# Two-layer relational graph convolution over sorted edges, with node-wise normalisation

A Trainium2 kernel in raw Bass, and a series of changes to it. Each change is traced through the code, then its result is given.

The kernel sorts the edge lists, builds edge, slot and degree tables, and then runs stages such as `sum_edges`, `convolve_nodes`, `relate_messages` and `finish_nodes`, each written as one block per engine. Most of their blocks walk groups of up to `J` = 3 tiles of 128 rows with `sweep`, whose middle part is a hardware loop unrolled `NB` = 4 times, and `s.at(d)` names the group d places ahead of the current step. In `sum_edges` the gpsimd queue gathers rows through `index`, the vector engine builds the selection matrices `S` and `Q`, the tensor engine forms running segment sums in `psT`, and the scalar engine copies them to `T`. Buffers rotate over four slots by `g.par` or two by `g.side`. Within a stage, hand-written semaphores order the engines: 1 per compute step counted, 16 per DMA, with one DMA semaphore per slot.

## The inputs

The reference program's inputs, by name, type and shape:

~~~text
x: float32 [50000, 256]
src: int32 [25000]
dst: int32 [25000]
edge_type_8: int32 [25000]
L0_gnn_W: float32 [256, 256]
L0_gnn_b: float32 [256]
L0_gnn_gamma: float32 [256]
L0_gnn_beta: float32 [256]
L1_gnn_weight: float32 [8, 256, 256]
L1_gnn_gamma: float32 [256]
L1_gnn_beta: float32 [256]
~~~

## The kernel

This version passes the check below. Parts that the changes do not touch are left out, as marked.

~~~python
from contextlib import ExitStack
import concourse.bass as bass
from concourse import mybir
F32 = mybir.dt.float32
BF16 = mybir.dt.bfloat16
I32 = mybir.dt.int32
ALU = mybir.AluOpType
ACT = mybir.ActivationFunctionType
P = 128
J = 3
NB = 4
RELS = 8
EPS = 1e-5
EARLY = 4
NOWHERE = 1.0e6
class Plan:
    def __init__(self, rows):
        self.rows = rows
        self.full_tiles, self.tail = divmod(rows, P)
        assert self.full_tiles % J == 0
        self.full_groups = self.full_tiles // J
        self.groups = self.full_groups + (self.tail > 0)
# ... lines 23 to 35 left out
    def at(self, d):
        return Group(self.plan, self.loop, self.r + d)
# ... lines 38 to 49 left out
    def col(self, table, j, n=None):
        n = self.n if n is None else n
        if isinstance(self.number, int):
            return table[0:n, self.number * J + j:self.number * J + j + 1]
        return table[0:n, bass.ds(self.number * J + j, 1)]
    def tile(self, j):
        return self.number * J + (j + 1)
    def loads(self, each=1):
        return self.half * (16 * J * each) + 16 * self.tiles * each
def sweep(eng, plan, start, lo, hi, end, step):
    turns = max(0, (hi - lo) // NB)
    for r in range(start, lo if turns else end):
        step(Group(plan, 0, r))
    if turns:
        with eng.Fori(0, turns) as i:
            for u in range(NB):
                step(Group(plan, i, lo + u))
        for r in range(lo + NB * turns, end):
            step(Group(plan, 0, r))
# ... lines 69 to 71 left out
def wait(eng, sem, value):
    if isinstance(value, int) and value <= 0:
        return
    eng.wait_ge(sem, value)
class Ctx:
# ... lines 77 to 84 left out
    def sb(self, name, shape, dt=F32):
        return self.stack.enter_context(self.nc.sbuf_tensor(f"{self.name}_{name}", shape, dt))
    def ps(self, name, shape):
        return self.stack.enter_context(self.nc.psum_tensor(f"{self.name}_{name}", shape, F32))
    def sem(self, name):
        self.used.append(self.stack.enter_context(self.nc.semaphore(f"{self.name}_{name}")))
        return self.used[-1]
# ... lines 92 to 102 left out
class Chain:
    def __init__(self, eng, sem, base=0):
        self.eng, self.sem, self.base, self.n = eng, sem, base, 0
    def __call__(self, ins):
        self.n += 1
        ins.then_inc(self.sem, 1)
        self.eng.wait_ge(self.sem, self.base + self.n)
def gather(pool, out, table, index, limit):
    return pool.indirect_dma_start(
        out=out, out_offset=None, in_=table[:, :],
        in_offset=bass.IndirectOffsetOnAxis(ap=index, axis=0), bounds_check=limit, oob_is_err=False)
class Scatter:
    def __init__(self, c, k, first):
        self.k, self.first = k, first
        self.pair = c.sb("slot_pair", [P, 2, J, 2], I32)
        self.s_put = c.pool_sems("scattered", 2)
        self.s_copied, self.s_gate = c.sem("pair_copied"), c.sem("scatter_gate")
    def put(self, pool, limit, group, b, half, tiles=J):
        at = (group + self.first) * J
        span = slice(at, at + tiles) if isinstance(at, int) else bass.ds(at, tiles)
        wait(pool, self.s_put[b], half * (16 * J))
        pool.sem_inc(self.s_gate, 1)
        pool.tensor_copy(self.pair[:, b, 0:tiles, 0], self.k.src_i[:, span]).then_inc(self.s_copied, 1)
        pool.tensor_copy(self.pair[:, b, 0:tiles, 1], self.k.slot_at[:, span]).then_inc(self.s_copied, 1)
        pool.wait_ge(self.s_copied, 2 * group + 2)
        pool.sem_inc(self.s_gate, 1)
        for j in range(tiles):
            pool.indirect_dma_start(
# ... lines 131 to 133 left out
                oob_is_err=False).then_inc(self.s_put[b], 16)
    def landed(self, eng, groups, tail=0):
        for b in range(2):
            tiles = sum(J for e in range(b, groups, 2)) + (tail if groups % 2 == b else 0)
            wait(eng, self.s_put[b], 16 * tiles)
def stage_indices(nc, dve, g, index, table, s_gate, s_idx):
    if g.exists:
        dve.sem_inc(s_gate, 1)
        nc.vector.tensor_copy(index[0:g.n, g.par, 0:g.tiles], g.cols(table)).then_inc(s_idx, 1)
def order_edges(nc, k, src, dst, rel):
    E = k.E
    C = -(-E // P)
    DIGIT = 3
    BINS = 1 << DIGIT
    PASSES = -(-k.N.bit_length() // DIGIT)
    OWN = 11 + 4 * BINS
    rows_dram = nc.dram_tensor("sort_rows", (P * C, 4), I32, kind="Internal").ap()
    with Ctx(nc, "oe", k.whole) as c:
# ... lines 152 to 175 left out
        loads = sum((n // C > 0) + (n % C > 0) for _, _, n in lists)
        def parts(a, first, n, kind):
            full, rest = divmod(n, C)
            pairs = [(a[first:first + full * C].rearrange("(r i) -> r i", i=C), raw[0:full, kind, :])] if full else []
            if rest:
                pairs.append((a[first + full * C:first + n].rearrange("(r i) -> r i", r=1),
                              raw[full:full + 1, kind, 0:rest]))
            return pairs
        @block.sync
        def _(sp):
            for dram, there in k.const_loads:
                sp.dma_start(there, dram).then_inc(s_const, 16)
            sp.wait_ge(s_pad, 4)
            for kind, (a, first, n) in enumerate(lists):
                for there, here in parts(a, first, n, kind):
                    sp.dma_start(here, there).then_inc(s_raw, 16)
            for a, copy in ((src, k.src_list), (dst, k.dst_list), (rel, k.rel_list)):
                sp.dma_start(copy, a).then_inc(s_copied, 16)
            for dram, there in k.weight_loads:
                sp.dma_start(there, dram).then_inc(k.s_weights, 16)
            sp.wait_ge(s_copied, 48)
            sp.wait_ge(s_flag, 1)
            out_of_order = sp.value_load(flag[0:1, 0:1], min_val=0, max_val=P * C)
            with sp.If(out_of_order > 0):
                sp.wait_ge(s_made, 1)
                sp.dma_start(rows_dram.rearrange("(p t) f -> p t f", p=P), rows[:, :, :]).then_inc(s_listed, 16)
                with sp.Fori(0, PASSES + 1) as i:
                    sp.wait_ge(s_whole, i + 1)
                    sp.dma_start(rows[:, :, :], rows_dram.rearrange("(p t) f -> p t f", p=P)).then_inc(s_loaded, 16)
                sp.wait_ge(s_split, 1)
                for kind, a in ((1, k.dst_list), (2, k.src_list), (3, k.rel_list)):
                    for there, here in parts(a, 0, E, kind):
                        sp.dma_start(there, here).then_inc(s_out, 16)
                sp.wait_ge(s_out, 16 * 3 * ((E // C > 0) + (E % C > 0)))
            sp.wait_ge(s_const, 16 * len(k.const_loads))
        @block.gpsimd
        def _(pool):
# ... lines 213 to 237 left out
        def _(dve):
            V = nc.vector
            dve.wait_ge(s_raw, 16 * loads)
            V.tensor_tensor(late[:, :], raw[:, 1, :], raw[:, 0, :], ALU.is_gt).then_inc(s_late, 1)
            dve.wait_ge(s_late, 1)
# ... lines 243 to 282 left out
        def _(pe):
            pe.wait_ge(s_late, 2)
            pe.wait_ge(s_const, 16 * len(k.const_loads))
            nc.tensor.matmul(ps[:, 0:1], k.ones[:, :], unsorted[:, :], start=True, stop=True).then_inc(s_sum, 1)
            pe.wait_ge(s_flag, 1)
            out_of_order = pe.value_load(flag[0:1, 0:1], min_val=0, max_val=P * C)
            with pe.If(out_of_order > 0):
                with pe.Fori(0, PASSES) as i:
                    pe.wait_ge(s_total, i + 1)
                    nc.tensor.matmul(ps[:, 0:BINS], k.below[:, :], total[:, :], start=True, stop=True)
                    nc.tensor.matmul(ps[:, BINS:2 * BINS], k.ones[:, :], total[:, :], start=True,
                                     stop=True).then_inc(s_before, 1)
def edge_tables(nc, k, src, dst, rel):
    E, ET, BT = k.E, k.edges.tiles, k.slots.tiles
    with Ctx(nc, "et", k.whole) as c:
# ... lines 298 to 325 left out
        def _(sp):
            sp.wait_ge(s_pad, 4)
            for kind, (a, first, n) in enumerate(lists):
                full, rest = divmod(n, P)
                for ch in range(chunks):
                    rows = min(full - ch * P, P)
                    if rows > 0:
                        at = first + ch * P * P
                        sp.dma_start(raw[0:rows, kind, ch, :],
                                     a[at:at + rows * P].rearrange("(r i) -> r i", i=P)).then_inc(s_rows, 16)
                if rest:
                    at = first + full * P
                    sp.dma_start(raw[full % P:full % P + 1, kind, full // P, 0:rest],
                                 a[at:at + rest].rearrange("(r i) -> r i", r=1)).then_inc(s_rows, 16)
            sp.wait_ge(s_zero, 1)
            sp.dma_start(k.slot_src_dram.rearrange("(p t) o -> p (t o)", p=P), k.slot_src[:, :]).then_inc(s_back, 16)
            sp.wait_ge(s_back, 16)
            sp.wait_ge(k.s_weights, 16 * len(k.weight_loads))
        @block.gpsimd
        def _(pool):
            for kind, fill in enumerate((0, k.N, k.N, RELS)):
                pool.memset(raw[:, kind, :, :], fill).then_inc(s_pad, 1)
            pool.memset(k.ones_b[:, :], 1.0)
            pool.memset(k.eps[:, :], EPS)
            pool.memset(k.slot_src[:, :], 0).then_inc(s_zero, 1)
        @block.vector
        def _(dve):
            own = Chain(dve, s_own)
            own(nc.vector.memset(zeros[:, :], 0.0))
            dve.wait_ge(s_rows, 16 * loads)
            own(nc.vector.tensor_copy(rawf[:, :, :, :], raw[:, :, :, :]))
            nc.vector.tensor_tensor(rawf[:, 2, :, :], rawf[:, 1, :, :], rawf[:, 2, :, :],
# ... lines 358 to 413 left out
        def _(pe):
            pe.wait_ge(s_rowf, 1)
            for kind in range(4):
                for ch in range(chunks):
                    w = min(ET - ch * P, P)
                    last = nc.tensor.transpose(ps[:, kind * chunks + ch, 0:w], rawf[0:w, kind, ch, :],
                                               k.ident[0:w, 0:w])
            last.then_inc(s_turned, 1)
            pe.wait_ge(s_total, 1)
            nc.tensor.matmul(ps_count[:, 0:RELS], k.below[:, :], total[:, :], start=True, stop=True)
            nc.tensor.matmul(ps_count[:, RELS:2 * RELS], k.ones[:, :], total[:, :], start=True,
                             stop=True).then_inc(s_before, 1)
def degree_tables(nc, k):
    ET, NT = k.edges.tiles, k.node_cols
    HOT = 4
    with Ctx(nc, "dt", k.whole) as c:
# ... lines 430 to 448 left out
        def each_tile(eng, step):
# ... lines 450 to 455 left out
            for t in range(HOT * (turns + 1), ET):
                step(t, t % HOT)
        def column(table, t):
            return table[:, t:t + 1] if isinstance(t, int) else table[:, bass.ds(t, 1)]
        @block.vector
        def _(dve):
            def step(t, b):
                wait(dve, s_counted, t - HOT + 1)
                nc.vector.tensor_scalar(hot_low[:, b, :], iota_low[:, :], column(k.dst_low, t), None, ALU.is_equal)
                nc.vector.tensor_scalar(hot_high[:, b, :], iota_high[:, :], column(k.dst_high, t), None,
                                        ALU.is_equal).then_inc(s_hot, 1)
# ... lines 467 to 489 left out
            for ch in range(-(-NT // P)):
                w = min(NT - ch * P, P)
                dve.wait_ge(s_turn, -(-NT // P))
                nc.vector.tensor_copy(turned[0:w, ch, :], ps_turn[0:w, ch, :]).then_inc(s_copied, 1)
        @block.gpsimd
        def _(pool):
            last_slot = pool.to_reg(k.slot_src_dram.shape[0] - 1)
            for g in range(2):
                slots.put(pool, last_slot, g, g, 0)
            if early > 2:
                with pool.Fori(0, early // 2 - 1) as i:
                    for u in range(2):
                        slots.put(pool, last_slot, 2 * i + 2 + u, u, i + 1)
            slots.landed(pool, early)
        @block.scalar
        def _(act):
            act.wait_ge(s_hist, 1)
            nc.scalar.activation(tmp[:, 1, :], tmp[:, 0, :], ACT.Sqrt).then_inc(s_root, 1)
        @block.tensor
        def _(pe):
            def step(t, b):
                pe.wait_ge(s_hot, t + 1)
                nc.tensor.matmul(ps_hist[:, 0:NT], hot_low[:, b, :], hot_high[:, b, :],
                                 start=isinstance(t, int) and t == 0,
                                 stop=isinstance(t, int) and t == ET - 1).then_inc(s_counted, 1)
            each_tile(pe, step)
            pe.wait_ge(s_hist, 1)
            nc.tensor.matmul(ps_sum[:, 0, 0:NT], k.ones[:, :], hist[:, :], start=True, stop=True)
            nc.tensor.matmul(ps_sum[:, 1, 0:NT], k.upto[:, :], hist[:, :], start=True, stop=True).then_inc(s_sums, 1)
            pe.wait_ge(s_dinv, 1)
            for ch in range(-(-NT // P)):
                w = min(NT - ch * P, P)
                nc.tensor.transpose(ps_turn[0:w, ch, :], k.dinv[:, ch * P:ch * P + w],
                                    k.ident[:, :]).then_inc(s_turn, 1)
        @block.sync
        def _(sp):
            n = -(-NT // P)
            for ch in range(n):
                w = min(NT - ch * P, P)
                sp.wait_ge(s_copied, ch + 1)
                sp.dma_start(k.dinv_dram[ch * P * P:ch * P * P + w * P, :].rearrange("(r i) o -> r (i o)", i=P),
                             turned[0:w, ch, :]).then_inc(s_out, 16)
            sp.wait_ge(s_out, 16 * n)
def sum_edges(nc, k, layer, dst):
    plan, D = k.edges, k.D
    first = layer == 0
    W = D if first else 2 * D
    with Ctx(nc, f"se{layer}", k.whole) as c:
        index = c.sb("index", [P, NB, J], I32)
        X = c.sb("X", [P, NB, J, D]) if first else None
        H = c.sb("H", [P, NB, J, D])
        dv = c.sb("dv", [P, NB, J])
        dst_row = c.sb("dst_row", [P, NB, J * P], I32)
        S = c.sb("S", [P, NB, J, P])
        Q = c.sb("Q", [P, NB, J, P])
        T = c.sb("T", [P, NB, J, W])
# ... lines 546 to 554 left out
        block = c.block()
        lo, full = NB + 1, plan.full_groups
        @block.gpsimd
        def _(pool):
            table = k.x_dram if first else k.msg_dram
            limit = pool.to_reg(table.shape[0] - 1)
            nodes = pool.to_reg(k.dinv_dram.shape[0] - 1)
            def step(g):
                if first:
                    wait(pool, s_H, g.number - NB + 1)
                else:
                    wait(pool, s_mm, (g.number - NB + 1) * J)
                pool.wait_ge(s_idx, g.number + 1)
                pool.sem_inc(s_gate, 1)
                for j in range(g.tiles):
                    at = index[0:g.n, g.par, j:j + 1]
                    gather(pool, (X if first else H)[0:g.n, g.par, j, :], table, at, limit)\
                        .then_inc(s_gx[g.par], 16)
                    if first:
                        gather(pool, dv[0:g.n, g.par, j:j + 1], k.dinv_dram, at, nodes)\
                            .then_inc(s_gd[g.par], 16)
            sweep(pool, plan, 0, lo, full, plan.groups, step)
        @block.sync
        def _(sp):
            def step(s):
                g = s.at(4)
                if g.exists:
                    wait(sp, s_S, g.number - NB + 1)
                    n = g.tiles * g.n
                    if isinstance(g.number, int):
                        part = dst[g.number * J * P:g.number * J * P + n]
                    else:
                        part = dst[bass.ds(g.number * (J * P), n)]
                    sp.dma_start(dst_row[:, g.par, 0:n], part.partition_broadcast(P)).then_inc(s_dr[g.par], 16)
                g = s
                if g.exists:
                    sp.wait_ge(s_T, g.tile(g.tiles - 1))
                    sp.dma_start(g.rows(k.sums_dram), T[0:g.n, g.par, 0:g.tiles, 0:D]).then_inc(s_st[g.par], 16)
            sweep(sp, plan, -4, lo, full - 4, plan.groups, step)
            all_stored(sp, s_st, plan)
        @block.vector
        def _(dve):
            if not first:
                nc.vector.memset(k.total[:, :, :], 0.0).then_inc(s_zero, 1)
                dve.wait_ge(s_zero, 1)
            table = k.src_i if first else k.slot_i
            for r in range(NB):
                stage_indices(nc, dve, Group(plan, 0, r), index, table, s_gate, s_idx)
            def step(s):
                if not first and s.at(1).exists:
                    dve.wait_ge(s_gx[s.at(1).par], s.at(1).loads())
                    stage_indices(nc, dve, s.at(1 + NB), index, table, s_gate, s_idx)
                g = s.at(2)
                if g.exists:
                    n, q, w = g.n, g.par, g.tiles
                    wait(dve, s_mm, (g.number - NB + 1) * J)
                    dve.wait_ge(s_dr[q], 16 * g.half + 16)
                    for j in range(w):
                        row = dst_row[:, q, j * P:j * P + n]
                        nc.vector.tensor_scalar(S[0:n, q, j, 0:n], row[0:n, :], g.col(k.dst_f, j), None, ALU.is_equal)
                        last = nc.vector.tensor_scalar(Q[:, q, j, 0:n], row,
                                                       g.col(k.dst_before, j, P), None, ALU.is_equal)
                    last.then_inc(s_S, 1)
                    if first:
                        dve.wait_ge(s_gx[q], g.loads())
                        dve.wait_ge(s_gd[q], g.loads())
                        stage_indices(nc, dve, g.at(NB), index, table, s_gate, s_idx)
                        for j in range(w):
                            last = nc.vector.bn_stats(bn[0:n, g.side, j, :], X[0:n, q, j, :])
                        last.then_inc(s_stats, 1)
                        dve.wait_ge(s_stats, g.number + 1)
                        dve.sem_inc(s_gate, 1)
                        for j in range(w):
                            last = nc.vector.bn_aggr(mv[0:n, q, j, :], bn[0:n, g.side, j, :])
                        last.then_inc(s_var, 1)
                g = s.at(1)
                if g.exists and first:
                    n, q, w = g.n, g.par, g.tiles
                    dve.wait_ge(s_root, g.number + 1)
                    nc.vector.reciprocal(small[0:n, q, 1, 0:w], small[0:n, q, 0, 0:w]).then_inc(s_own, 1)
                    dve.wait_ge(s_own, 2 * g.number + 1)
                    nc.vector.tensor_tensor(small[0:n, q, 1, 0:w], small[0:n, q, 1, 0:w],
                                            dv[0:n, q, 0:w], ALU.mult).then_inc(s_own, 1)
                    dve.wait_ge(s_own, 2 * g.number + 2)
                    nc.vector.scalar_tensor_tensor(small[0:n, q, 2, 0:w], mv[0:n, q, 0:w, 0], -1.0,
                                                   small[0:n, q, 1, 0:w], ALU.mult, ALU.mult).then_inc(s_scale, 1)
                g = s.at(-2)
                if g.exists and not first:
                    n, q = g.n, g.par
                    dve.wait_ge(s_sq, g.tile(g.tiles - 1))
                    wait(dve, s_add, g.number)
                    for j in range(g.tiles):
                        last = nc.vector.scalar_tensor_tensor(k.total[0:n, j, :], T[0:n, q, j, :], g.col(k.last_f, j),
                                                              k.total[0:n, j, :], ALU.mult, ALU.add)
                    last.then_inc(s_add, 1)
            sweep(dve, plan, -2, lo, full - 2 - NB, plan.groups + 2, step)
        @block.scalar
        def _(act):
            def step(s):
                g = s
                if g.exists and first:
                    n, q = g.n, g.par
                    act.wait_ge(s_scale, g.number + 1)
                    wait(act, s_mm, (g.number - NB + 1) * J)
                    for j in range(g.tiles):
                        last = nc.scalar.activation(H[0:n, q, j, :], X[0:n, q, j, :], ACT.Relu,
                                                    bias=small[0:n, q, 2, j:j + 1], scale=small[0:n, q, 1, j:j + 1])
                    last.then_inc(s_H, 1)
                g, h = s.at(-1), s.at(-2)
                if g.exists:
                    wait(act, s_st[g.par], 16 * g.half)
                    if not first:
                        wait(act, s_add, g.number - NB + 1)
                for j in range(J):
                    if g.exists and j < g.tiles:
                        act.wait_ge(s_mm, g.tile(j))
                        nc.scalar.activation(T[0:g.n, g.par, j, 0:D], psT[g.side][j][0:g.n, 0:D],
                                             ACT.Copy).then_inc(s_T, 1)
                    if h.exists and not first and j < h.tiles:
                        act.wait_ge(s_T, h.tile(j))
                        nc.scalar.activation(T[0:h.n, h.par, j, D:2 * D], T[0:h.n, h.par, j, 0:D],
                                             ACT.Square).then_inc(s_sq, 1)
                g = s.at(2)
                if g.exists and first:
                    act.wait_ge(s_var, g.number + 1)
                    nc.scalar.activation(small[0:g.n, g.par, 0, 0:g.tiles], mv[0:g.n, g.par, 0:g.tiles, 1],
                                         ACT.Sqrt, bias=k.eps[0:g.n, :]).then_inc(s_root, 1)
            sweep(act, plan, -2, lo, full - 2, plan.groups + 2, step)
        @block.tensor
        def _(pe):
            def own_sum(g, j):
                if j >= g.tiles:
                    return
                if j == 0:
                    if first:
                        pe.wait_ge(s_H, g.number + 1)
                    else:
                        pe.wait_ge(s_gx[g.par], g.loads())
                    pe.wait_ge(s_S, g.number + 1)
                wait(pe, s_T, (g.number - 2) * J + j + 1)
                begin = isinstance(g.number, int) and g.number == 0 and j == 0
                ins = nc.tensor.matmul(psT[g.side][j][0:g.n, 0:D], S[0:g.n, g.par, j, 0:g.n], H[0:g.n, g.par, j, :],
                                       start=True, stop=begin)
                if begin:
                    ins.then_inc(s_mm, 1)
            def step(s):
                for j in range(J):
                    if s.exists and j < s.tiles and not (isinstance(s.number, int) and s.number == 0 and j == 0):
                        q = s.par
                        pe.wait_ge(s_T, s.tile(j) - 1)
                        pq, pj = (q, j - 1) if j else ((q - 1) % NB, J - 1)
                        nc.tensor.matmul(psT[s.side][j][0:s.n, 0:D], Q[:, q, j, 0:s.n], T[:, pq, pj, 0:D],
                                         start=False, stop=True).then_inc(s_mm, 1)
                    if s.at(1).exists:
                        own_sum(s.at(1), j)
            sweep(pe, plan, -1, lo, full - 1, plan.groups, step)
def convolve_nodes(nc, k):
    plan, edges, D = k.nodes, k.edges, k.D
    assert plan.full_groups >= 2 * (edges.full_groups - k.early_groups)
    KC = D // P
    with Ctx(nc, "cn", k.whole) as c:
        index = c.sb("index", [P, NB, J], I32)
        X = c.sb("X", [P, NB, J, D])
        A = c.sb("A", [P, NB, J, D])
        Y = c.sb("Y", [P, NB, J, D])
        YT = c.sb("YT", [P, 2, J * D])
        O = c.sb("O", [P, NB, J, 2 * D])
# ... lines 722 to 738 left out
        def _(sp):
            def step(s):
                g = s.at(5)
                if g.exists:
                    wait(sp, s_relu, g.number - NB + 1)
                    sp.dma_start(X[0:g.n, g.par, 0:g.tiles, :], g.rows(k.x_dram)).then_inc(s_x[g.par], 16)
                g = s.at(-1)
                if g.exists:
                    sp.wait_ge(s_o, g.number + 1)
                    sp.dma_start(g.rows(k.o_dram), O[0:g.n, g.par, 0:g.tiles, 0:D]).then_inc(s_st[g.par], 16)
            sweep(sp, plan, -5, lo, plan.full_groups - 5, end, step)
            all_stored(sp, s_st, plan)
            slots.landed(sp, late, edges.tail > 0)
            sp.dma_start(k.slot_src[:, :], k.slot_src_dram.rearrange("(p t) o -> p (t o)", p=P)).then_inc(s_got, 16)
            sp.wait_ge(s_got, 16)
        @block.gpsimd
        def _(pool):
# ... lines 756 to 759 left out
            def step(s, scatters=True):
                g = s.at(3)
                if g.exists:
                    wait(pool, s_y, g.number - NB + 1)
                    pool.sem_inc(s_gate, 1)
                    pool.tensor_copy(index[0:g.n, g.par, 0:g.tiles], g.cols(k.sum_row)).then_inc(s_idx, 1)
                    pool.wait_ge(s_idx, g.number + 1)
                    pool.sem_inc(s_gate, 1)
                    for j in range(g.tiles):
                        gather(pool, A[0:g.n, g.par, j, :], k.sums_dram, index[0:g.n, g.par, j:j + 1], limit)\
                            .then_inc(s_a[g.par], 16)
                if scatters and s.r % 2 == 0 and s.r >= 0:
                    group = s.loop * (NB // 2) + s.r // 2
                    if not isinstance(group, int) or group < late:
                        slots.put(pool, last_slot, group, (s.r // 2) % 2, s.half)
# ... lines 775 to 782 left out
        def _(dve):
            nc.vector.memset(k.total[:, :, :], 0.0).then_inc(s_zero, 1)
            dve.wait_ge(s_zero, 1)
            def step(s):
# ... lines 787 to 791 left out
                if f.exists:
                    dve.wait_ge(s_x[f.par], 16 * f.half + 16)
                    for j in range(f.tiles):
                        last = nc.vector.bn_stats(bn[0:f.n, f.side, j, :], X[0:f.n, f.par, j, :])
# ... lines 796 to 903 left out
def column_norm(nc, k, layer, gamma, beta, coef):
    D, N = k.D, k.N
# ... lines 906 to 918 left out
        def _(sp):
            sp.dma_start(gb[0:1, 0, :], gamma.rearrange("(a d) -> a d", a=1)).then_inc(s_in, 16)
            sp.dma_start(gb[0:1, 1, :], beta.rearrange("(a d) -> a d", a=1)).then_inc(s_in, 16)
        @block.vector
        def _(dve):
            own = Chain(dve, s_own)
            dve.wait_ge(s_sum, 1)
            own(nc.vector.tensor_scalar(stat[:, :], ps_stat[0:1, 0:2 * D], 1.0 / N, None, ALU.mult))
            own(nc.vector.tensor_tensor(t[:, 0, :], stat[:, 0:D], stat[:, 0:D], ALU.mult))
            own(nc.vector.tensor_tensor(t[:, 0, :], stat[:, D:2 * D], t[:, 0, :], ALU.subtract))
            nc.vector.tensor_scalar(t[:, 0, :], t[:, 0, :], 0.0, EPS, ALU.max, ALU.add).then_inc(s_var, 1)
            dve.wait_ge(s_root, 1)
            own(nc.vector.reciprocal(t[:, 2, :], t[:, 1, :]))
            dve.wait_ge(s_in, 32)
            own(nc.vector.tensor_tensor(row[:, 0:D], t[:, 2, :], gb[0:1, 0, :], ALU.mult))
            own(nc.vector.tensor_tensor(t[:, 0, :], row[:, 0:D], stat[:, 0:D], ALU.mult))
            nc.vector.tensor_tensor(row[:, D:2 * D], gb[0:1, 1, :], t[:, 0, :], ALU.subtract).then_inc(s_row, 1)
            dve.wait_ge(s_all, 1)
            own(nc.vector.tensor_copy(coef[:, :], ps[:, 0:2 * D]))
            if layer:
                split_row(own, nc, k, coef[:, D:2 * D], k.shift_parts[:, :], work, work_b)
        @block.scalar
        def _(act):
            act.wait_ge(s_var, 1)
            nc.scalar.activation(t[:, 1, :], t[:, 0, :], ACT.Sqrt).then_inc(s_root, 1)
        @block.tensor
        def _(pe):
            for j in range(J):
                last = nc.tensor.matmul(ps_stat[0:1, 0:2 * D], k.ones[:, 0:1], k.total[:, j, :],
                                        start=j == 0, stop=j == J - 1)
            last.then_inc(s_sum, 1)
            pe.wait_ge(s_row, 1)
            nc.tensor.matmul(ps[:, 0:2 * D], k.ones[0:1, :], row[0:1, :], start=True, stop=True).then_inc(s_all, 1)
def relate_messages(nc, k):
    plan, D = k.slots, k.D
    KC = D // P
    NEWTON = 3
    OWN = 3 + 3 * NEWTON
    with Ctx(nc, "rm", k.whole) as c:
        index = c.sb("index", [P, NB, J], I32)
        X = c.sb("X", [P, NB, J, D])
        O = c.sb("O", [P, NB, J, D])
        H = c.sb("H", [P, 2, J, D])
        HT = c.sb("HT", [P, 2, J * D])
        M = c.sb("M", [P, NB, J, D])
# ... lines 964 to 979 left out
        def _(pool):
            limit = pool.to_reg(k.N - 1)
            def step(g):
                wait(pool, s_x1, g.number - NB + 1)
                pool.wait_ge(s_idx, g.number + 1)
                pool.sem_inc(s_gate, 1)
                for j in range(J):
                    gather(pool, O[:, g.par, j, :], k.o_dram, index[:, g.par, j:j + 1], limit)\
                        .then_inc(s_ob[g.par], 16)
                wait(pool, s_relu, g.number - NB + 1)
                pool.sem_inc(s_gate, 1)
                for j in range(J):
                    gather(pool, X[:, g.par, j, :], k.x_dram, index[:, g.par, j:j + 1], limit)\
                        .then_inc(s_x[g.par], 16)
            sweep(pool, plan, 0, lo, plan.groups, plan.groups, step)
        @block.sync
        def _(sp):
            def step(g):
                sp.wait_ge(s_m, g.number + 1)
                sp.dma_start(g.rows(k.msg_dram), M[:, g.par, :, :]).then_inc(s_st[g.par], 16)
            sweep(sp, plan, 0, lo, plan.groups, plan.groups, step)
            all_stored(sp, s_st, plan)
        @block.vector
        def _(dve):
            V = nc.vector
            for r in range(NB):
                stage_indices(nc, dve, Group(plan, 0, r), index, k.slot_src, s_gate, s_idx)
            def step(s):
                g, f, z = s, s.at(1), s.at(2)
                def scale_o():
                    if z.exists:
                        dve.wait_ge(s_ob[z.par], z.loads())
                        V.tensor_tensor(O[:, z.par, :, :], O[:, z.par, :, :],
                                        k.coef0[:, 0:D].unsqueeze(1).broadcast_to([P, J, D]), ALU.mult)\
# ... lines 1014 to 1020 left out
                def add_x():
                    if f.exists:
                        dve.wait_ge(s_th, f.number + 1)
                        dve.wait_ge(s_x[f.par], f.loads())
                        stage_indices(nc, dve, f.at(NB), index, k.slot_src, s_gate, s_idx)
                        V.tensor_tensor(X[:, f.par, :, :], X[:, f.par, :, :], O[:, f.par, :, :],
                                        ALU.add).then_inc(s_x1, 1)
                def stats(j):
                    if f.exists:
                        if j == 0:
                            dve.wait_ge(s_x1, f.number + 1)
                        V.bn_stats(bn[:, f.side, j, :], X[:, f.par, j, :]).then_inc(s_stats, 1)
                def means(j):
                    if f.exists:
                        if j == 0:
                            dve.wait_ge(s_stats, f.tile(J - 1))
                            dve.sem_inc(s_gate, 1)
                        V.bn_aggr(mv[:, f.side, j, :], bn[:, f.side, j, :]).then_inc(s_mean, 1)
                def result(n, make):
                    if g.exists:
# ... lines 1041 to 1044 left out
                if g.exists:
                    dve.wait_ge(s_mean, g.tile(J - 1))
# ... lines 1047 to 1073 left out
        def _(act):
            def step(s):
                g = s.at(-1)
                if g.exists:
                    act.wait_ge(s_turn, g.number + 1)
                    wait(act, s_mm, g.number - 1)
                    nc.scalar.activation(HT[:, g.side, :], psH[g.side][:, 0:J * D], ACT.Copy).then_inc(s_ht, 1)
                g = s.at(2)
                if g.exists:
                    act.wait_ge(s_z, g.number + 1)
                    nc.scalar.activation(O[:, g.par, :, :], O[:, g.par, :, :], ACT.Tanh).then_inc(s_th, 1)
                g = s
                if g.exists:
                    q = g.par
                    act.wait_ge(s_scale, g.number + 1)
                    wait(act, s_turn, g.number - 1)
                    for j in range(J):
                        last = nc.scalar.activation(H[:, g.side, j, :], X[:, q, j, :], ACT.Relu,
                                                    bias=small[:, q, 1, j:j + 1], scale=small[:, q, 0, j:j + 1])
                    last.then_inc(s_relu, 1)
                g = s.at(-2)
                if g.exists:
                    act.wait_ge(s_mm, g.number + 1)
                    wait(act, s_st[g.par], 16 * g.half)
                    nc.scalar.activation(M[:, g.par, :, :],
                                         psM[g.side][:, 0:J * D].rearrange("p (j d) -> p j d", d=D),
                                         ACT.Copy).then_inc(s_m, 1)
            run(act, -2, step)
        @block.tensor
        def _(pe):
            def step(s):
                g = s.at(-1)
                if g.exists:
                    pe.wait_ge(s_ht, g.number + 1)
                    wait(pe, s_m, g.number - 1)
                    for j in range(J):
                        col = g.number * J + j
                        off = pe.value_load(k.tile_weight[0:1, col:col + 1] if isinstance(col, int)
                                            else k.tile_weight[0:1, bass.ds(col, 1)], min_val=0,
                                            max_val=(RELS - 1) * D)
                        for kc in range(KC):
                            at = (j * KC + kc) * P
                            last = nc.tensor.matmul(psM[g.side][:, j * D:(j + 1) * D], HT[:, g.side, at:at + P],
                                                    k.w1[:, kc, bass.ds(off, D)], start=kc == 0, stop=kc == KC - 1)
                    last.then_inc(s_mm, 1)
                g = s
                if g.exists:
                    pe.wait_ge(s_relu, g.number + 1)
                    wait(pe, s_ht, g.number - 1)
                    for j in range(J):
                        for kc in range(KC):
                            at = (j * KC + kc) * P
                            last = nc.tensor.transpose(psH[g.side][:, at:at + P],
                                                       H[:, g.side, j, kc * P:(kc + 1) * P], k.ident[:, :])
                    last.then_inc(s_turn, 1)
            run(pe, 0, step)
def finish_nodes(nc, k, out):
    plan, D = k.nodes, k.D
    with Ctx(nc, "fn", k.whole) as c:
        index = c.sb("index", [P, NB, J], I32)
        X = c.sb("X", [P, NB, J, D])
        Z = c.sb("Z", [P, NB, J, D])
        A = c.sb("A", [P, NB, J, D])
        R = c.sb("R", [P, NB, J, D])
# ... lines 1138 to 1146 left out
        def _(sp):
            def step(s):
                g = s.at(3)
                if g.exists:
                    wait(sp, s_mm, g.number - NB + 1)
                    sp.dma_start(Z[0:g.n, g.par, 0:g.tiles, :], g.rows(k.o_dram)).then_inc(s_ob[g.par], 16)
                g = s.at(2)
                if g.exists:
                    wait(sp, s_r, g.number - NB + 1)
                    sp.dma_start(X[0:g.n, g.par, 0:g.tiles, :], g.rows(k.x_dram)).then_inc(s_x[g.par], 16)
                g = s.at(-1)
                if g.exists:
                    sp.wait_ge(s_r, g.number + 1)
                    sp.dma_start(g.rows(out), R[0:g.n, g.par, 0:g.tiles, :]).then_inc(s_st[g.par], 16)
            run(sp, -3, step)
            all_stored(sp, s_st, plan)
        @block.gpsimd
        def _(pool):
            limit = pool.to_reg(k.E - 1)
            pool.memset(A[:, :, :, :], 0.0).then_inc(s_init, 1)
            pool.wait_ge(s_init, 1)
            def step(s):
                g = s.at(3)
                if not g.exists:
                    return
                wait(pool, s_mm, g.number - NB + 1)
                pool.sem_inc(s_gate, 1)
                pool.tensor_copy(index[0:g.n, g.par, 0:g.tiles], g.cols(k.sum_row)).then_inc(s_idx, 1)
                pool.wait_ge(s_idx, g.number + 1)
                pool.sem_inc(s_gate, 1)
                for j in range(g.tiles):
                    gather(pool, A[0:g.n, g.par, j, :], k.sums_dram, index[0:g.n, g.par, j:j + 1], limit)\
                        .then_inc(s_a[g.par], 16)
            run(pool, -3, step)
        @block.vector
        def _(dve):
            def step(s):
                g = s.at(1)
                if g.exists:
                    n, q, w = g.n, g.par, g.tiles
                    dve.wait_ge(s_ob[q], 16 * g.half + 16)
                    nc.vector.tensor_tensor(Z[0:n, q, 0:w, :], Z[0:n, q, 0:w, :],
                                            k.coef0[0:n, 0:D].unsqueeze(1).broadcast_to([n, w, D]), ALU.mult)\
                        .then_inc(s_own, 1)
                    dve.wait_ge(s_own, g.number + 1)
                    nc.vector.tensor_tensor(Z[0:n, q, 0:w, :], Z[0:n, q, 0:w, :],
                                            k.coef0[0:n, D:2 * D].unsqueeze(1).broadcast_to([n, w, D]), ALU.add)\
                        .then_inc(s_z, 1)
                    dve.wait_ge(s_a[q], g.loads())
                    for j in range(w):
                        last = nc.vector.scalar_tensor_tensor(A[0:n, q, j, :], A[0:n, q, j, :], g.col(k.has_edge, j),
# ... lines 1198 to 1200 left out
                if g.exists:
                    n, q, w = g.n, g.par, g.tiles
                    dve.wait_ge(s_x[q], 16 * g.half + 16)
                    wait(dve, s_st[q], 16 * g.half)
                    dve.wait_ge(s_mm, g.number + 1)
                    nc.vector.tensor_tensor(R[0:n, q, 0:w, :],
                                            psR[g.side][0:n, 0:w * D].rearrange("p (j d) -> p j d", d=D),
# ... lines 1208 to 1210 left out
        def _(act):
            def step(s):
                g = s.at(1)
                if g.exists:
                    act.wait_ge(s_z, g.number + 1)
                    nc.scalar.activation(Z[0:g.n, g.par, 0:g.tiles, :], Z[0:g.n, g.par, 0:g.tiles, :],
                                         ACT.Tanh).then_inc(s_th, 1)
            run(act, -1, step)
        @block.tensor
        def _(pe):
            def step(g):
                if not g.exists:
                    return
                n, q = g.n, g.par
                pe.wait_ge(s_th, g.number + 1)
                pe.wait_ge(s_u, g.number + 1)
                wait(pe, s_r, g.number - 1)
                for j in range(g.tiles):
                    at = psR[g.side][0:n, j * D:(j + 1) * D]
                    nc.tensor.matmul(at, k.ones_b[:, 0:n], k.shift_parts[:, :], start=True, stop=False)
                    nc.tensor.matmul(at, k.ident[0:n, 0:n], Z[0:n, q, j, :], start=False, stop=False)
                    last = nc.tensor.matmul(at, k.ident[0:n, 0:n], A[0:n, q, j, :], start=False, stop=True)
                last.then_inc(s_mm, 1)
            run(pe, 0, step)
class Names:
    pass
def build(nc, x, src, dst, rel, w0, b0, g0, be0, w1, g1, be1, consts, out):
# ... lines 1238 to 1240 left out
    D = k.D
# ... lines 1242 to 1246 left out
    ET, BT, NT = k.edges.tiles, k.slots.tiles, k.node_cols
    k.early_groups = 2 * (k.edges.full_groups // EARLY)
    k.x_dram = x
    dram = lambda name, shape, dt: nc.dram_tensor(name, shape, dt, kind="Internal").ap()
# ... lines 1251 to 1295 left out
_INS = ['x', 'src', 'dst', 'edge_type_8', 'L0_gnn_W', 'L0_gnn_b', 'L0_gnn_gamma', 'L0_gnn_beta',
        'L1_gnn_weight', 'L1_gnn_gamma', 'L1_gnn_beta']
def kernel(**inputs):
# ... lines 1299 to 1304 left out
    def given(name, a):
        arrays[name] = a
        return nc.dram_tensor(name, a.shape, _mybir.dt.from_np(a.dtype), kind="ExternalInput").ap()
# ... lines 1308 to 1311 left out
    shapes_only = [
        _np.eye(P, dtype=_np.float32), _np.ones((P, P), _np.float32),
        (n[:, None] < n[None, :]).astype(_np.float32), (n[:, None] <= n[None, :]).astype(_np.float32),
        _np.tile(_np.arange(512, dtype=_np.float32), (P, 1)), _np.stack([last, last - 1], 1)]
    args.append([given(f"const_{i}_dram", _np.ascontiguousarray(a)) for i, a in enumerate(shapes_only)])
    shape = inputs['x'].shape
    args.append(nc.dram_tensor("out_0_dram", shape, _mybir.dt.float32, kind="ExternalOutput").ap())
# ... lines 1319 to 1322 left out
~~~

## The check

Each version is built for the chip and then run in the instruction-level simulator with its race detector on. The run must end, and the outputs must be finite and agree with the reference within bounds. A version can fail by a data race (a PSUM bank conflict among them), a semaphore race, a deadlock, NaN or inf, wrong values, a read of memory that it has not written, or a refusal by the build. The simulator fills memory that was never written with NaN and refuses most reads of bytes that still belong to an earlier tile.

## Change 1, to the kernel above

~~~diff
--- before.py
+++ after.py
@@ -633,15 +633,16 @@
                     dve.wait_ge(s_root, g.number + 1)
                     nc.vector.reciprocal(small[0:n, q, 1, 0:w], small[0:n, q, 0, 0:w]).then_inc(s_own, 1)
                     dve.wait_ge(s_own, 2 * g.number + 1)
+                    dve.wait_ge(s_gd[q], g.loads())
                     nc.vector.tensor_tensor(small[0:n, q, 1, 0:w], small[0:n, q, 1, 0:w],
                                             dv[0:n, q, 0:w], ALU.mult).then_inc(s_own, 1)
                     dve.wait_ge(s_own, 2 * g.number + 2)
                     nc.vector.scalar_tensor_tensor(small[0:n, q, 2, 0:w], mv[0:n, q, 0:w, 0], -1.0,
                                                    small[0:n, q, 1, 0:w], ALU.mult, ALU.mult).then_inc(s_scale, 1)
-                g = s.at(-2)
+                g = s.at(-1)
                 if g.exists and not first:
                     n, q = g.n, g.par
-                    dve.wait_ge(s_sq, g.tile(g.tiles - 1))
+                    dve.wait_ge(s_sq, g.number + 1)
                     wait(dve, s_add, g.number)
                     for j in range(g.tiles):
                         last = nc.vector.scalar_tensor_tensor(k.total[0:n, j, :], T[0:n, q, j, :], g.col(k.last_f, j),
~~~

The change makes the vector step of `sum_edges` wait on `s_gd` before it reads `dv`, and moves the `k.total` update from `s.at(-2)` to `s.at(-1)`, waiting for `s_sq` at `g.number + 1`. Two things are to be checked: whether `s_gd[q]` reaches `g.loads()` without needing a later vector step, and whether `s_sq` at `g.number + 1` means every tile's squares in `T` are written.

In the layer where `first` is true, the gpsimd step raises `s_gd[g.par]` by 16 for each `dv` gather, and `g.loads()` counts 16 per tile. The group taken as `s.at(1)` was `s.at(2)` one vector step earlier, where `dve.wait_ge(s_gd[q], g.loads())` already stands with the same slot and value. The added wait is met when it is reached, and no later vector step feeds it.

The scalar step still issues one `ACT.Square` per tile, each with `.then_inc(s_sq, 1)`, so group 0 takes `s_sq` through 1, 2 and 3. In the second layer the vector step waits for `g.number + 1`, which is 1 for group 0, and then reads `T[0:n, q, j, :]` for j = 0, 1 and 2, all `2 * D` columns.

Tile 1's square comes later on the scalar queue, behind another `s_mm` wait and another copy. When the wait opens, columns `D:2 * D` of tiles 1 and 2 are unwritten and their bytes still belong to an earlier stage's buffer. The vector read of `T` is refused.

Verdict: it reads memory that it has not written, or goes out of bounds.

Result: the version read memory that it had not written, or went out of bounds.

~~~text
RuntimeError: Attempt to read data for sbuf tensor se1_T (id: 127) accessed memory that's potentially conflicting with
  - rm_HT (line 86, 
~~~

## Change 2, to the kernel above

~~~diff
--- before.py
+++ after.py
@@ -638,16 +638,16 @@
                     dve.wait_ge(s_own, 2 * g.number + 2)
                     nc.vector.scalar_tensor_tensor(small[0:n, q, 2, 0:w], mv[0:n, q, 0:w, 0], -1.0,
                                                    small[0:n, q, 1, 0:w], ALU.mult, ALU.mult).then_inc(s_scale, 1)
-                g = s.at(-2)
+                g = s.at(-1)
                 if g.exists and not first:
                     n, q = g.n, g.par
-                    dve.wait_ge(s_sq, g.tile(g.tiles - 1))
+                    dve.wait_ge(s_sq, g.number + 1)
                     wait(dve, s_add, g.number)
                     for j in range(g.tiles):
                         last = nc.vector.scalar_tensor_tensor(k.total[0:n, j, :], T[0:n, q, j, :], g.col(k.last_f, j),
                                                               k.total[0:n, j, :], ALU.mult, ALU.add)
                     last.then_inc(s_add, 1)
-            sweep(dve, plan, -2, lo, full - 2 - NB, plan.groups + 2, step)
+            sweep(dve, plan, -2, lo, full - 2 - NB, plan.groups + 1, step)
         @block.scalar
         def _(act):
             def step(s):
@@ -660,26 +660,25 @@
                         last = nc.scalar.activation(H[0:n, q, j, :], X[0:n, q, j, :], ACT.Relu,
                                                     bias=small[0:n, q, 2, j:j + 1], scale=small[0:n, q, 1, j:j + 1])
                     last.then_inc(s_H, 1)
-                g, h = s.at(-1), s.at(-2)
-                if g.exists:
-                    wait(act, s_st[g.par], 16 * g.half)
+                g = s.at(-1)
+                if g.exists:
+                    n, q, w = g.n, g.par, g.tiles
+                    wait(act, s_st[q], 16 * g.half)
                     if not first:
                         wait(act, s_add, g.number - NB + 1)
-                for j in range(J):
-                    if g.exists and j < g.tiles:
+                    for j in range(w):
                         act.wait_ge(s_mm, g.tile(j))
-                        nc.scalar.activation(T[0:g.n, g.par, j, 0:D], psT[g.side][j][0:g.n, 0:D],
-                                             ACT.Copy).then_inc(s_T, 1)
-                    if h.exists and not first and j < h.tiles:
-                        act.wait_ge(s_T, h.tile(j))
-                        nc.scalar.activation(T[0:h.n, h.par, j, D:2 * D], T[0:h.n, h.par, j, 0:D],
-                                             ACT.Square).then_inc(s_sq, 1)
+                        last = nc.scalar.activation(T[0:n, q, j, 0:D], psT[g.side][j][0:n, 0:D], ACT.Copy)
+                        last.then_inc(s_T, 1)
+                    if not first:
+                        act.wait_ge(s_T, g.tile(w - 1))
+                        nc.scalar.activation(T[0:n, q, 0:w, D:2 * D], T[0:n, q, 0:w, 0:D], ACT.Square).then_inc(s_sq, 1)
                 g = s.at(2)
                 if g.exists and first:
                     act.wait_ge(s_var, g.number + 1)
                     nc.scalar.activation(small[0:g.n, g.par, 0, 0:g.tiles], mv[0:g.n, g.par, 0:g.tiles, 1],
                                          ACT.Sqrt, bias=k.eps[0:g.n, :]).then_inc(s_root, 1)
-            sweep(act, plan, -2, lo, full - 2, plan.groups + 2, step)
+            sweep(act, plan, -2, lo, full - 2, plan.groups + 1, step)
         @block.tensor
         def _(pe):
             def own_sum(g, j):
~~~

The change replaces the per-tile `Square` activations of `sum_edges` by one per group, issued after that group's copies, and updates `k.total` at `s.at(-1)` with both sweeps one step shorter. Two things are to be checked: whether `s_sq` at `g.number + 1` covers all of the group's squares in `T`, and whether sweeps ending at `plan.groups + 1` still reach the last group.

For each second-layer group the scalar step issues w copies, each raising `s_T`, and then waits for `s_T` at `g.tile(w - 1)`, which is 3 * `g.number` + w. One `ACT.Square` then reads `T[0:n, q, 0:w, 0:D]`, writes `D:2 * D` of all w tiles and raises `s_sq` once. A count of `g.number + 1` therefore means that every square of that group is written before the vector engine reads `T`. The slot is reused four groups later, after `wait(act, s_add, g.number - NB + 1)` shows that its addition to `k.total` is over.

In `sweep` the last loop is `range(lo + NB * turns, end)`, so an end of `plan.groups + 1` gives a last r of `plan.groups`, whose `s.at(-1)` is group `plan.groups - 1`, the last one.

The earlier wait closes no circle. Vector step s blocks on group s - 1, which needs tensor step s - 1. That step uses `S` up to group s, built at vector step s - 2, and gathers whose second-layer indices were staged at step s - 5 or in the prologue, and which wait for `s_mm` through group s - 4.

Verdict: it passes the check.

Result: the version passed the check.

## Change 3, on top of change 2

~~~diff
--- before.py
+++ after.py
@@ -191,8 +191,8 @@
                     sp.dma_start(here, there).then_inc(s_raw, 16)
             for a, copy in ((src, k.src_list), (dst, k.dst_list), (rel, k.rel_list)):
                 sp.dma_start(copy, a).then_inc(s_copied, 16)
-            for dram, there in k.weight_loads:
-                sp.dma_start(there, dram).then_inc(k.s_weights, 16)
+            for dram, there in k.const_loads:
+                sp.dma_start(there, dram).then_inc(s_const, 16)
             sp.wait_ge(s_copied, 48)
             sp.wait_ge(s_flag, 1)
             out_of_order = sp.value_load(flag[0:1, 0:1], min_val=0, max_val=P * C)
@@ -340,7 +340,6 @@
             sp.wait_ge(s_zero, 1)
             sp.dma_start(k.slot_src_dram.rearrange("(p t) o -> p (t o)", p=P), k.slot_src[:, :]).then_inc(s_back, 16)
             sp.wait_ge(s_back, 16)
-            sp.wait_ge(k.s_weights, 16 * len(k.weight_loads))
         @block.gpsimd
         def _(pool):
             for kind, fill in enumerate((0, k.N, k.N, RELS)):
~~~

The change replaces the loop over `k.weight_loads` in `order_edges` by a second loop over `k.const_loads` raising `s_const`, and drops the wait on `k.s_weights` in `edge_tables`. Two things are to be checked: whether a wait for `s_const` at `16 * len(k.const_loads)` guarantees settled constants, and whether the destinations of `k.weight_loads` are filled before they are read.

The sync block of `order_edges` opens with a loop over `k.const_loads`, and the new loop repeats it after the `s_pad` wait, the list loads and the three copies. With L entries the two loops raise `s_const` to 32 * L, while the waits stay at `16 * len(k.const_loads)`. No wait on `s_const` stands between the loops.

Every destination listed in `k.const_loads` thus receives two DMAs. The Trainium skill's page "DMA: Bandwidth & Descriptors" states that an earlier DMA on the same engine and queue need not have finished writing when a later one completes; the ordering that a kernel author has is the completion semaphore. The second write of each destination races with the first, and a count of 16 * L can contain increments of the second loop. Both writes carry the same bytes, but nothing orders them, and that is what the race detector refuses.

The removed loop was the printed load of `k.weight_loads`, and the removed wait checked it in `edge_tables`. Losing both is a second fault, met later, because the repeated constant writes are issued near the head of `order_edges`.

Verdict: it fails with a data race.

Result: the version failed with a data race.

~~~text
RaceCondition: Single-core race (core 0)
WRITE(k_ident) without proper synchronization with prior op WRITE(k_ident) that updates oe_constants to 16, but this WRITE only waited on oe_constants >= 0. Both are SDMA packets (numbered per (queue, engine) ring, over the whole run, in the order their producers registered them): prior is packets on HWDGE queue of SP (qSPDynamicHW) engines 0,1,2,3,4,5,6,7,8,9,10,11,12,13,14,15 (#0 on engine 0); current is packets on HWDGE queue of SP (qSPDynamicHW) engines 0,1,2,3,4,5,6,7,8,9,10,11,12,13,14,15 (#17 on engine 0): same ring (engine 0), but no packet from #0 up to (not including) #17 carries DMB [cut]
[cut]
~~~
